# A change to a kernel

A Trainium2 kernel in Tile for eight cores. Each change is traced through the code before it is run; then its result is given, and at the end why.

## The inputs

From the reference program:

~~~python
kernel_name = 'mk_sandwich_d1_jaxref_r4_856e08'
~~~

The reference program's inputs, by name, type and shape, before any split over the cores:

~~~text
L0_attn_hidden_states: bfloat16 [4, 1024, 512]
L0_attn_W_in: bfloat16 [512, 2048]
L0_attn_b_in: bfloat16 [2048]
L0_attn_conv_w: bfloat16 [4, 1024]
L0_attn_conv_b: bfloat16 [1024]
L0_attn_W_x: bfloat16 [1024, 160]
L0_attn_W_dt: bfloat16 [128, 1024]
L0_attn_b_dt: bfloat16 [1024]
L0_attn_W_out: bfloat16 [1024, 512]
L0_attn_b_out: bfloat16 [512]
L0_attn_a_log: bfloat16 [1024, 16]
L0_attn_d_param: bfloat16 [1024]
L0_ffn_SU_ug: bfloat16 [512]
L0_ffn_SU_dp: bfloat16 [2048]
L0_ffn_Wscale_ug: bfloat16 [4096]
L0_ffn_Wscale_dp: bfloat16 [512]
L0_ffn_W_up: bfloat16 [2048, 512]
L0_ffn_W_gate: bfloat16 [2048, 512]
L0_ffn_W_down: bfloat16 [512, 2048]
~~~

## The kernel

This version passes the check below. Lines that stand in the diff are not repeated here, as marked.

~~~python
import numpy as np
import ml_dtypes
from concourse import mybir
import concourse.bass as bass
AF = mybir.ActivationFunctionType
ALU = mybir.AluOpType
BF = mybir.dt.bfloat16
F32 = mybir.dt.float32
G = [list(range(8))]
W8 = ("core_a", "core_b", "hbm")
EPS = 1e-5
def input_shard_spec():
    return {
        "L0_attn_conv_w": (None, W8),
        "L0_attn_conv_b": (W8,),
        "L0_attn_W_x": (W8, None),
        "L0_attn_W_dt": (None, W8),
        "L0_attn_b_dt": (W8,),
        "L0_attn_a_log": (W8, None),
        "L0_attn_d_param": (W8,),
        "L0_ffn_W_up": (W8, None),
        "L0_ffn_W_gate": (W8, None),
        "L0_ffn_W_down": (W8, None),
        "L0_ffn_Wscale_dp": (W8,),
    }
def _had(n):
    h = np.array([[1.0]], dtype=np.float32)
    while h.shape[0] < n:
        h = np.block([[h, h], [h, -h]])
    return h
def kernel(tc, ins, outs):
    nc = tc.nc
    out = outs[0]
    I = {k.split("_", 2)[2]: v for k, v in ins.items()}
    x = I["hidden_states"]
    consts = np.zeros((128, 320), dtype=np.float32)
    consts[:, 0:128] = np.eye(128)
    consts[:, 128:256] = _had(128)
    consts[np.arange(128), 256 + np.arange(128) % 64] = 1.0
    table = nc.inline_tensor(consts.astype(ml_dtypes.bfloat16), name="consts")
    H4 = _had(4)
    pid = nc.sync.partition_id()
    from contextlib import ExitStack
    with ExitStack() as es:
        cp = es.enter_context(tc.sbuf_pool(name="cp", bufs=1))
        wp = es.enter_context(tc.sbuf_pool(name="wp", bufs=2))
        psm = es.enter_context(tc.psum_pool(name="psm", bufs=2))
        psd = es.enter_context(tc.psum_pool(name="psd", bufs=2))
        psy = es.enter_context(tc.psum_pool(name="psy", bufs=1))
        dp = es.enter_context(tc.tile_pool(name="dp", bufs=2, space=bass.MemoryType.DRAM))
# ... lines 51 to 178 stand in the diff
            for r in range(8):
# ... lines 180 to 406 stand in the diff
~~~

## The check

Each version is built for the chip and then run in the instruction-level simulator with its race detector on. The run must end, and the outputs must be finite and agree with the reference within bounds. A version can fail by a data race, a semaphore race, a deadlock, NaN or inf, wrong values, a read of memory that it has not written, or a refusal by the build. The simulator fills memory that was never written with NaN and refuses most reads of bytes that still belong to an earlier tile. Tile gives a tile its slot at its first write; tiles of one tag take their slots in the order in which the code first writes them, while other ready work may be reordered; a deadlock over slots is found when the kernel is built.

## Change 1, to the kernel above

~~~diff
--- before.py
+++ after.py
@@ -51,128 +51,153 @@
         def misc(name, dt=F32, n=512):
             return psm.tile([128, n], dt, name=name, tag="misc")
         cst = cp.tile([128, 320], BF, name="cst")
-        nc.sync.dma_start(out=cst[:], in_=table[:])
+        nc.scalar.dma_start(out=cst[:], in_=table[:])
         ident, had, mask = cst[:, 0:128], cst[:, 128:256], cst[:, 256:320]
         xo = cp.tile([128, 4, 512], BF, name="xo")
-        for h in range(2):
-            nc.sync.dma_start(
-                out=xo[64 * h:64 * h + 64, :, :],
-                in_=x[:, bass.ds(pid * 64 + 512 * h, 64), :].rearrange("b q f -> q b f"),
-            )
-        wi = cp.tile([128, 4, 256], BF, name="wi")
-        for g in range(2):
-            nc.sync.dma_start(
-                out=wi[:, :, 128 * g:128 * g + 128],
-                in_=I["W_in"][:, bass.ds(pid * 128 + 1024 * g, 128)].rearrange("(c p) d -> p c d", p=128),
-            )
-        bi = cp.tile([128, 2], BF, name="bi")
-        for g in range(2):
-            nc.sync.dma_start(out=bi[:, g:g + 1], in_=I["b_in"][bass.ds(pid * 128 + 1024 * g, 128)].rearrange("(p o) -> p o", o=1))
+        for b0, b1 in ((0, 1), (1, 4)):
+            for h in range(2):
+                nc.sync.dma_start(
+                    out=xo[64 * h:64 * h + 64, b0:b1, :],
+                    in_=x[b0:b1, bass.ds(pid * 64 + 512 * h, 64), :].rearrange("b q f -> q b f"),
+                )
+            if b0 == 0:
+                wi = cp.tile([128, 4, 256], BF, name="wi")
+                bi = cp.tile([128, 2], BF, name="bi")
+                for g in range(2):
+                    nc.sync.dma_start(
+                        out=wi[:, :, 128 * g:128 * g + 128],
+                        in_=I["W_in"][:, bass.ds(pid * 128 + 1024 * g, 128)].rearrange("(c p) d -> p c d", p=128),
+                    )
+                for g in range(2):
+                    nc.sync.dma_start(out=bi[:, g:g + 1], in_=I["b_in"][bass.ds(pid * 128 + 1024 * g, 128)].rearrange("(p o) -> p o", o=1))
         vec = cp.tile([128, 7], BF, name="vec")
-        nc.sync.dma_start(out=vec[:, 0:4], in_=I["conv_w"][:, :].rearrange("k d -> d k"))
+        nc.scalar.dma_start(out=vec[:, 0:4], in_=I["conv_w"][:, :].rearrange("k d -> d k"))
         for j, k in enumerate(("conv_b", "b_dt", "d_param")):
-            nc.sync.dma_start(out=vec[:, 4 + j:5 + j], in_=I[k][:].rearrange("(p o) -> p o", o=1))
+            nc.scalar.dma_start(out=vec[:, 4 + j:5 + j], in_=I[k][:].rearrange("(p o) -> p o", o=1))
         wx = cp.tile([128, 160], BF, name="wx")
-        nc.sync.dma_start(out=wx[:], in_=I["W_x"][:, :])
+        nc.scalar.dma_start(out=wx[:], in_=I["W_x"][:, :])
         wdt = cp.tile([128, 128], BF, name="wdt")
         nc.sync.dma_start(out=wdt[:], in_=I["W_dt"][:, :])
         alog = cp.tile([128, 16], BF, name="alog")
         nc.sync.dma_start(out=alog[:], in_=I["a_log"][:, :])
         wo = cp.tile([128, 8, 512], BF, name="wo")
-        nc.sync.dma_start(out=wo[:], in_=I["W_out"][:, :].rearrange("(c p) f -> p c f", p=128))
         bo = cp.tile([1, 512], BF, name="bo")
-        nc.sync.dma_start(out=bo[:], in_=I["b_out"][:].rearrange("(o f) -> o f", o=1))
-        wu = wp.tile([128, 4, 512], BF, name="wu", tag="act", bufs=3)
-        for g, k in enumerate(("W_up", "W_gate")):
-            nc.sync.dma_start(out=wu[:, 2 * g:2 * g + 2, :], in_=I[k][:, :].rearrange("(i p) f -> p i f", p=128))
-        wdn = wp.tile([64, 2048], BF, name="wdn", tag="act", bufs=3)
-        nc.sync.dma_start(out=wdn[:], in_=I["W_down"][:, :])
+        wuwd = wp.tile([128, 4096], BF, name="wuwd", tag="og", bufs=1)
+        wu = wuwd[:, 0:2048].rearrange("p (i f) -> p i f", i=4)
+        wdn = wuwd[0:64, 2048:4096]
         fv = cp.tile([128, 38], BF, name="fv")
-        nc.sync.dma_start(out=fv[:, 0:4], in_=I["SU_ug"][:].rearrange("(c p) -> p c", p=128))
-        nc.sync.dma_start(out=fv[:, 4:20], in_=I["SU_dp"][:].rearrange("(c p) -> p c", p=128))
-        nc.sync.dma_start(out=fv[:, 20:36], in_=I["Wscale_ug"][0:2048].rearrange("(c p) -> p c", p=128))
-        nc.sync.dma_start(out=fv[:, 36:38], in_=I["Wscale_ug"][bass.ds(pid * 256 + 2048, 256)].rearrange("(c p) -> p c", p=128))
         wsd = cp.tile([64, 1], BF, name="wsd")
-        nc.sync.dma_start(out=wsd[:], in_=I["Wscale_dp"][:].rearrange("(p o) -> p o", o=1))
+        def late_loads_1():
+            for g, k in enumerate(("W_up", "W_gate")):
+                nc.sync.dma_start(out=wu[:, 2 * g:2 * g + 2, :], in_=I[k][:, :].rearrange("(i p) f -> p i f", p=128))
+            nc.sync.dma_start(out=fv[:, 36:38], in_=I["Wscale_ug"][bass.ds(pid * 256 + 2048, 256)].rearrange("(c p) -> p c", p=128))
+            nc.sync.dma_start(out=wdn, in_=I["W_down"][:, :])
+            nc.sync.dma_start(out=wsd[:], in_=I["Wscale_dp"][:].rearrange("(p o) -> p o", o=1))
+        def late_loads_2():
+            nc.sync.dma_start(out=fv[:, 0:4], in_=I["SU_ug"][:].rearrange("(c p) -> p c", p=128))
+            nc.sync.dma_start(out=fv[:, 4:20], in_=I["SU_dp"][:].rearrange("(c p) -> p c", p=128))
+            nc.sync.dma_start(out=fv[:, 20:36], in_=I["Wscale_ug"][0:2048].rearrange("(c p) -> p c", p=128))
+            nc.sync.dma_start(out=bo[:], in_=I["b_out"][:].rearrange("(o f) -> o f", o=1))
+            for j in range(4):
+                nc.sync.dma_start(out=wo[:, 2 * j:2 * j + 2, :], in_=I["W_out"][256 * j:256 * j + 256, :].rearrange("(c p) f -> p c f", p=128))
         nhalf = cp.tile([128, 4], F32, name="nhalf")
         nc.vector.memset(nhalf[:], -0.5)
         ones = cp.tile([1, 128], BF, name="ones")
         nc.vector.memset(ones[:], 1.0)
-        def layernorm_stats(src, tag):
-            st = wp.tile([128, 6], F32, name="st", tag=tag + "st")
-            mv = wp.tile([128, 2], F32, name="mv", tag=tag + "mv")
-            ve = wp.tile([128, 1], F32, name="ve", tag=tag + "ve")
-            rs = wp.tile([128, 1], F32, name="rs", tag=tag + "rs")
-            nc.vector.bn_stats(st[:], src)
-            nc.vector.bn_aggr(mv[:], st[:])
-            nc.vector.tensor_scalar(ve[:], mv[:, 1:2], EPS, None, ALU.add)
-            nc.gpsimd.tensor_tensor(rs[:], ve[:], nhalf[:, 0:1], ALU.pow)
-            return mv, rs
-        def ln1(b):
-            mv, rs = layernorm_stats(xo[:, b, :], "l1")
-            xn = wp.tile([128, 512], BF, name="xn", tag="xn", bufs=1)
-            nc.vector.tensor_scalar(xn[:], xo[:, b, :], mv[:, 0:1], rs[:, 0:1], ALU.subtract, ALU.mult)
-            return xn
-        vecf = cp.tile([128, 7], F32, name="vecf")
-        nc.vector.tensor_copy(vecf[:], vec[:])
-        diag = cp.tile([128, 5, 128], BF, name="diag")
-        for j in range(4):
-            nc.vector.tensor_scalar(diag[:, j, :], ident, vecf[:, j:j + 1], None, ALU.mult)
-        nc.vector.tensor_scalar(diag[:, 4, :], ident, vecf[:, 6:7], None, ALU.mult)
-        A = cp.tile([128, 16], F32, name="A")
         hid = [cp.tile([128, 1027], BF, name=f"hid{i}") for i in range(2)]
         for hh in hid:
             nc.vector.memset(hh[:, 0:3], 0.0)
+        pay = cp.tile([128, 256], BF, name="pay")
+        nc.vector.memset(pay[:, 128:256], 0.0)
+        vecf = cp.tile([128, 7], F32, name="vecf")
+        diag = cp.tile([128, 5, 128], BF, name="diag")
+        A = cp.tile([128, 16], F32, name="A")
+        mean1 = cp.tile([128, 4], F32, name="mean1")
+        nmean1 = cp.tile([128, 4], F32, name="nmean1")
+        rstd1 = cp.tile([128, 4], F32, name="rstd1")
         S = {}
-        def phase_a(b):
-            xn = ln1(b)
-            yield
+        W = {}
+        def small(name, n=1):
+            return wp.tile([128, n], F32, name=name, tag=name)
+        def ln1_stats(b0, b1):
+            v1 = small("v1", 4)
+            for b in range(b0, b1):
+                st = small("st", 6)
+                mv = small("mv", 2)
+                nc.vector.bn_stats(st[:], xo[:, b, :])
+                nc.vector.bn_aggr(mv[:], st[:])
+                nc.vector.tensor_copy(mean1[:, b:b + 1], mv[:, 0:1])
+                nc.vector.tensor_scalar(v1[:, b:b + 1], mv[:, 1:2], EPS, None, ALU.add)
+            nc.gpsimd.tensor_tensor(rstd1[:, b0:b1], v1[:, b0:b1], nhalf[:, b0:b1], ALU.pow)
+            nc.vector.tensor_scalar(nmean1[:, b0:b1], mean1[:, b0:b1], -1.0, None, ALU.mult)
+        def collective(key, outs_, sems=1):
+            c = tc.collective(replica_groups=G, shared_outs=[t[:] for t in outs_], sems=sems)
+            S[key] = (c, c.__enter__())
+            return S[key][1]
+        def close(key):
+            S.pop(key)[0].__exit__(None, None, None)
+        def a_norm(b):
+            xn = wp.tile([128, 512], BF, name="xn", tag="xn", bufs=1)
+            nc.vector.tensor_scalar(xn[:], xo[:, b, :], mean1[:, b:b + 1], rstd1[:, b:b + 1], ALU.subtract, ALU.mult)
             pt = psm.tile([128, 4, 128], BF, name="pt", tag="misc")
             for c in range(4):
                 nc.tensor.transpose(pt[:, c, :], xn[:, 128 * c:128 * c + 128], ident)
             xt = wp.tile([128, 4, 128], BF, name="xt", tag="xt", bufs=1)
             nc.scalar.copy(xt[:], pt[:])
-            xg = wp.tile([128, 8, 4, 128], BF, name="xg", tag="xg", bufs=1)
-            with tc.collective(replica_groups=G, shared_outs=[xg[:]], sems=1) as cc:
-                inc = cc.remote_dma_broadcast_einops(
-                    xg[:].rearrange("p r c q -> p r (c q)"), xt[:].rearrange("p c q -> p (c q)"),
-                    remote_sem=cc.sems[0], repeat="R p f -> S p R f")
-                cc.wait_inc(cc.sems[0], inc, acquire=[xg[:]])
-            yield
-            hd = hid[b % 2]
+            S["xt", b] = xt
+        def c1_ready(b):
+            S["xg", b] = wp.tile([128, 8, 4, 128], BF, name="xg", tag="xg", bufs=1)
+            collective("c1", [S["xg", b]])
+        def c1_go(b):
+            cc, xg = S["c1"][1], S["xg", b]
+            inc = cc.remote_dma_broadcast_einops(
+                xg[:].rearrange("p r c q -> p r (c q)"), S.pop(("xt", b))[:].rearrange("p c q -> p (c q)"),
+                remote_sem=cc.sems[0], repeat="R p f -> S p R f")
+            cc.wait_inc(cc.sems[0], inc, acquire=[xg[:]])
+            close("c1")
+        def a_hid(b):
+            hd, xg = hid[b % 2], S["xg", b]
             for h in range(2):
                 ph = misc("ph")
                 for c in range(4):
                     nc.tensor.matmul(ph[:].rearrange("p (r q) -> p r q", r=8), wi[:, c, 0:128],
                                      xg[:, :, c, 64 * h:64 * h + 64], start=c == 0, stop=c == 3)
                 nc.scalar.activation(hd[:, 3 + 512 * h:515 + 512 * h], ph[:], AF.Identity, bias=bi[:, 0:1])
-            yield
-            cv = wp.tile([128, 8, 2, 64], BF, name="cv", tag="cv")
-            sg = wp.tile([128, 1024], BF, name="sg", tag="sg")
+        def a_conv(b):
+            hd = hid[b % 2]
+            cv = S["cv", b] = wp.tile([128, 8, 2, 64], BF, name="cv", tag="cv")
             for h in range(2):
                 pc = misc("pc")
                 for k in range(4):
                     nc.tensor.matmul(pc[:], diag[:, k, :], hd[:, k + 512 * h:k + 512 * h + 512], start=k == 0, stop=k == 3)
                 nc.scalar.activation(cv[:, :, h, :], pc[:].rearrange("p (s q) -> p s q", s=8), AF.Silu, bias=vec[:, 4:5])
-            yield
-            xp = wp.tile([128, 8, 160], BF, name="xp", tag="xp", bufs=1)
-            cvr = cv[:].rearrange("p s h q -> p s (h q)")
+        def a_gate(b):
+            xg = S.pop(("xg", b))
+            sg = S["sg", b] = wp.tile([128, 1024], BF, name="sg", tag="sg")
+            for h in range(2):
+                pg = misc("pg")
+                for c in range(4):
+                    nc.tensor.matmul(pg[:].rearrange("p (r q) -> p r q", r=8), wi[:, c, 128:256],
+                                     xg[:, :, c, 64 * h:64 * h + 64], start=c == 0, stop=c == 3)
+                nc.scalar.activation(sg[:, 512 * h:512 * h + 512], pg[:], AF.Silu, bias=bi[:, 1:2])
+        def a_xp(b):
+            xp = S["xp", b] = wp.tile([128, 8, 160], BF, name="xp", tag="xp", bufs=1)
+            cvr = S["cv", b][:].rearrange("p s h q -> p s (h q)")
             for s0, s1 in ((0, 3), (3, 6), (6, 8)):
                 pp = misc("pp")
                 for s in range(s0, s1):
                     nc.tensor.matmul(pp[:, 160 * (s - s0):160 * (s - s0) + 160], cvr[:, s, :], wx[:], start=True, stop=True)
                 nc.scalar.copy(xp[:, s0:s1, :].rearrange("p s f -> p (s f)"), pp[:, 0:160 * (s1 - s0)])
-            xr = wp.tile([128, 8, 160], BF, name="xr", tag="xr", bufs=1)
-            with tc.collective(replica_groups=G, shared_outs=[xr[:]], sems=1) as cc:
-                inc = cc.remote_dma_broadcast_einops(xr[:], xp[:], remote_sem=cc.sems[0], rearrange="R p S f -> S p R f")
-                cc.wait_inc(cc.sems[0], inc, acquire=[xr[:]])
-            for h in range(2):
-                pg = misc("pg")
-                for c in range(4):
-                    nc.tensor.matmul(pg[:].rearrange("p (r q) -> p r q", r=8), wi[:, c, 128:256],
-                                     xg[:, :, c, 64 * h:64 * h + 64], start=c == 0, stop=c == 3)
-                nc.scalar.activation(sg[:, 512 * h:512 * h + 512], pg[:], AF.Silu, bias=bi[:, 1:2])
-            yield
+        def c2_ready(b):
+            S["xr", b] = wp.tile([128, 8, 160], BF, name="xr", tag="xr", bufs=1)
+            collective("c2", [S["xr", b]])
+        def c2_go(b):
+            cc, xr = S["c2"][1], S["xr", b]
+            inc = cc.remote_dma_broadcast_einops(xr[:], S.pop(("xp", b))[:], remote_sem=cc.sems[0], rearrange="R p S f -> S p R f")
+            cc.wait_inc(cc.sems[0], inc, acquire=[xr[:]])
+            close("c2")
+        def a_red(b):
+            xr = S.pop(("xr", b))
             pr = misc("pr")
             for r in range(8):
                 nc.tensor.matmul(pr[:, 0:128], xr[:, r, 0:128], ident, start=r == 0, stop=r == 7)
@@ -180,227 +205,391 @@
                 nc.tensor.matmul(pr[0:16, 128:256], xr[:, r, 144:160], ident, start=r == 0, stop=r == 7)
             for r in range(8):
                 nc.tensor.matmul(pr[:, 256:272], ident, xr[:, r, 128:144], start=r == 0, stop=r == 7)
-            pay = wp.tile([128, 256], BF, name="pay", tag="pay", bufs=1)
-            nc.vector.memset(pay[:, 128:256], 0.0)
             nc.scalar.copy(pay[:, 0:128], pr[:, 0:128])
             nc.scalar.copy(pay[0:16, 128:256], pr[0:16, 128:256])
-            bd = wp.tile([128, 16, 64], BF, name="bd", tag="bd", bufs=1)
+            bd = S["bd", b] = wp.tile([128, 16, 64], BF, name="bd", tag="xp", bufs=1)
             nc.vector.tensor_tensor(bd[:], pr[:, 256:272, None].to_broadcast([128, 16, 64]),
                                     mask[:, None, :].to_broadcast([128, 16, 64]), ALU.mult)
-            pyg = wp.tile([128, 8, 256], BF, name="pyg", tag="pyg", bufs=1)
-            bdg = [wp.tile([128, 8, 4, 64], BF, name="bdg", tag="bdg", bufs=5) for _ in range(4)]
-            with tc.collective(replica_groups=G, shared_outs=[pyg[:]] + [t[:] for t in bdg], sems=5) as cc:
-                i0 = cc.remote_dma_broadcast_einops(pyg[:], pay[:], remote_sem=cc.sems[0], repeat="R p f -> S p R f")
-                i1 = [cc.remote_dma_broadcast_einops(
-                    bdg[j][:].rearrange("p r n t -> p r (n t)"), bd[:, 4 * j:4 * j + 4, :].rearrange("p n t -> p (n t)"),
-                    remote_sem=cc.sems[1 + j], repeat="R p f -> S p R f") for j in range(4)]
-                cc.wait_inc(cc.sems[0], i0, acquire=[pyg[:]])
-                for j in range(4):
-                    cc.wait_inc(cc.sems[1 + j], i1[j], acquire=[bdg[j][:]])
-            cd = dp.tile([16, 1024], BF, name="cd", tag="cd")
+        def c3_ready(b):
+            S["pyg", b] = wp.tile([128, 8, 256], BF, name="pyg", tag="pyg", bufs=1)
+            S["bdg", b] = [wp.tile([128, 8, 4, 64], BF, name="bdg", tag="bdg", bufs=6) for _ in range(4)]
+            collective("c3", [S["pyg", b]] + S["bdg", b], sems=5)
+        def c3_go(b):
+            cc, pyg, bdg, bd = S["c3"][1], S["pyg", b], S["bdg", b], S.pop(("bd", b))
+            i0 = cc.remote_dma_broadcast_einops(pyg[:], pay[:], remote_sem=cc.sems[0], repeat="R p f -> S p R f")
+            i1 = [cc.remote_dma_broadcast_einops(
+                bdg[j][:].rearrange("p r n t -> p r (n t)"), bd[:, 4 * j:4 * j + 4, :].rearrange("p n t -> p (n t)"),
+                remote_sem=cc.sems[1 + j], repeat="R p f -> S p R f") for j in range(4)]
+            cc.wait_inc(cc.sems[0], i0, acquire=[pyg[:]])
+            for j in range(4):
+                cc.wait_inc(cc.sems[1 + j], i1[j], acquire=[bdg[j][:]])
+            close("c3")
+        def a_cd(b):
+            pyg = S["pyg", b]
+            cd = S["cd", b] = dp.tile([16, 1024], BF, name="cd", tag="cd")
             for h in range(2):
                 nc.sync.dma_start(
                     out=cd[:, 512 * h:512 * h + 512].rearrange("n (r q) -> n r q", r=8),
                     in_=pyg[0:16, :, 128 + 64 * h:192 + 64 * h])
-            cb = []
-            for j in range(8):
-                t = wp.tile([128, 2, 1024], BF, name="cb", tag="cb", bufs=6)
-                nc.sync.dma_start(
-                    out=t[:].rearrange("p n t -> p (n t)"),
-                    in_=cd[2 * j:2 * j + 2, :].rearrange("n t -> (n t)").rearrange("(o f) -> o f", o=1).to_broadcast([128, 2048]))
-                cb.append(t)
-            yield
-            dl = wp.tile([128, 1024], F32, name="dl", tag="dl")
+        def a_cb(b, j):
+            t = S["cb", b, j] = wp.tile([128, 2, 1024], BF, name="cb", tag="cb", bufs=5)
+            nc.sync.dma_start(
+                out=t[:].rearrange("p n t -> p (n t)"),
+                in_=S["cd", b][2 * j:2 * j + 2, :].rearrange("n t -> (n t)").rearrange("(o f) -> o f", o=1).to_broadcast([128, 2048]))
+        def a_delta(b):
+            pyg = S["pyg", b]
+            dl = S["dl", b] = wp.tile([128, 1024], F32, name="dl", tag="dl")
             for h in range(2):
                 pd = misc("pd")
                 nc.tensor.matmul(pd[:].rearrange("p (r q) -> p r q", r=8), wdt[:], pyg[:, :, 64 * h:64 * h + 64], start=True, stop=True)
                 nc.scalar.activation(dl[:, 512 * h:512 * h + 512], pd[:], AF.Softplus, bias=vec[:, 5:6])
-            dx = wp.tile([128, 8, 2, 64], BF, name="dx", tag="dx", bufs=1)
-            nc.vector.tensor_tensor(dx[:].rearrange("p r h q -> p h r q"), dl[:].rearrange("p (h r q) -> p h r q", h=2, r=8),
-                                    cv[:].rearrange("p r h q -> p h r q"), ALU.mult)
-            yield
+        def a_dx(b):
+            dx = S["dx", b] = wp.tile([128, 8, 2, 64], BF, name="dx", tag="dx", bufs=1)
+            nc.vector.tensor_tensor(dx[:].rearrange("p r h q -> p h r q"), S["dl", b][:].rearrange("p (h r q) -> p h r q", h=2, r=8),
+                                    S["cv", b][:].rearrange("p r h q -> p h r q"), ALU.mult)
+        def a_dxt(b):
             px = psm.tile([128, 8, 128], BF, name="px", tag="misc")
-            dxr = dx[:].rearrange("p r h q -> p r (h q)")
+            dxr = S.pop(("dx", b))[:].rearrange("p r h q -> p r (h q)")
             for r in range(8):
                 nc.tensor.transpose(px[:, r, :], dxr[:, r, :], ident)
-            dxt = wp.tile([128, 8, 128], BF, name="dxt", tag="dxt")
+            dxt = S["dxt", b] = wp.tile([128, 8, 128], BF, name="dxt", tag="dxt")
             nc.scalar.copy(dxt[:], px[:])
-            S[b] = (dl, dxt, bdg, cb, cv, sg)
-            yield
-        W = {}
-        def prep_ffn():
-            wos = wp.tile([128, 4, 2, 256], BF, name="wos", tag="act", bufs=3)
+        def p_up_scale():
             wsg = cp.tile([128, 2], F32, name="wsg")
             nc.vector.tensor_scalar(wsg[:], fv[:, 36:38], float(512 ** -0.5), None, ALU.mult)
             for i in range(2):
-                nc.gpsimd.tensor_scalar(wu[:, 2 + i, :], wu[:, 2 + i, :], wsg[:, i:i + 1], None, ALU.mult)
+                nc.vector.tensor_scalar(wu[:, 2 + i, :], wu[:, 2 + i, :], wsg[:, i:i + 1], None, ALU.mult)
+        def p_up_t():
+            wos = S["wos"] = wp.tile([128, 4, 2, 256], BF, name="wos", tag="act", bufs=2)
             for i in range(4):
                 pw = psm.tile([128, 4, 128], BF, name="pw", tag="misc")
                 for c in range(4):
                     nc.tensor.transpose(pw[:, c, :], wu[:, i, 128 * c:128 * c + 128], ident)
                 nc.scalar.copy(wos[:, :, i // 2, 128 * (i % 2):128 * (i % 2) + 128], pw[:])
-            yield
-            wug = cp.tile([128, 8, 4, 2, 256], BF, name="wug")
-            with tc.collective(replica_groups=G, shared_outs=[wug[:]], sems=1) as cc:
-                inc = cc.remote_dma_broadcast_einops(
-                    wug[:].rearrange("p r c g i -> p r (c g i)"), wos[:].rearrange("p c g i -> p (c g i)"),
-                    remote_sem=cc.sems[0], repeat="R p f -> S p R f")
-                cc.wait_inc(cc.sems[0], inc, acquire=[wug[:]])
-            yield
+        def c6_ready():
+            W["wug"] = cp.tile([128, 8, 4, 2, 256], BF, name="wug")
+            collective("c6", [W["wug"]])
+        def c6_go():
+            cc, wug = S["c6"][1], W["wug"]
+            inc = cc.remote_dma_broadcast_einops(
+                wug[:].rearrange("p r c g i -> p r (c g i)"), S.pop("wos")[:].rearrange("p c g i -> p (c g i)"),
+                remote_sem=cc.sems[0], repeat="R p f -> S p R f")
+            cc.wait_inc(cc.sems[0], inc, acquire=[wug[:]])
+            close("c6")
+        def p_dn_scale():
             wsf = cp.tile([64, 1], F32, name="wsf")
             nc.vector.tensor_copy(wsf[:], wsd[:])
-            nc.gpsimd.tensor_scalar(wdn[:], wdn[:], wsf[:, 0:1], None, ALU.mult)
+            nc.vector.tensor_scalar(wdn, wdn, wsf[:, 0:1], None, ALU.mult)
+        def p_dn_t():
             pw = psm.tile([128, 16, 64], BF, name="pw2", tag="misc")
             for c in range(16):
                 nc.tensor.transpose(pw[:, c, :], wdn[:, 128 * c:128 * c + 128], ident[0:64, 0:64])
-            b0 = wp.tile([128, 1024], F32, name="b0", tag="act", bufs=3)
-            b1 = wp.tile([128, 1024], F32, name="b1", tag="act", bufs=3)
+            b0 = S["b0"] = wp.tile([128, 1024], F32, name="b0", tag="act", bufs=2)
             nc.scalar.copy(b0[:], pw[:].rearrange("p c o -> p (c o)"))
-            bb = wp.tile([128, 1024], BF, name="bb", tag="fo")
+        def p_dn_fly(eng):
+            b0 = S.pop("b0")
+            b1 = wp.tile([128, 1024], F32, name="b1", tag="da", bufs=3)
+            bb = S["bb"] = wp.tile([128, 1024], BF, name="bb", tag="fo", bufs=1)
             src, dst = b0, b1
             for s in range(4):
                 hh = 64 << s
                 d = bb if s == 3 else dst
                 sv = src[:].rearrange("p (a two f) -> p a two f", two=2, f=hh)
                 dv = d[:].rearrange("p (a two f) -> p a two f", two=2, f=hh)
-                nc.gpsimd.tensor_tensor(dv[:, :, 0, :], sv[:, :, 0, :], sv[:, :, 1, :], ALU.add)
-                nc.gpsimd.tensor_tensor(dv[:, :, 1, :], sv[:, :, 0, :], sv[:, :, 1, :], ALU.subtract)
+                eng.tensor_tensor(dv[:, :, 0, :], sv[:, :, 0, :], sv[:, :, 1, :], ALU.add)
+                eng.tensor_tensor(dv[:, :, 1, :], sv[:, :, 0, :], sv[:, :, 1, :], ALU.subtract)
                 src, dst = d, src
-                yield
+        def p_dn_h():
             rsc = cp.tile([128, 16], F32, name="rsc")
             nc.vector.tensor_tensor(rsc[:], fv[:, 4:20], fv[:, 20:36], ALU.mult)
             nc.vector.tensor_scalar(rsc[:], rsc[:], float(2.0 ** -10), None, ALU.mult)
-            wdo = wp.tile([128, 16, 64], BF, name="wdo", tag="fo")
+            wdo = S["wdo"] = wp.tile([128, 16, 64], BF, name="wdo", tag="x1", bufs=1)
+            bb = S.pop("bb")
             for h in range(2):
                 ph = misc("phd")
                 nc.tensor.matmul(ph[:], had, bb[:, 512 * h:512 * h + 512], start=True, stop=True)
                 nc.vector.tensor_tensor(wdo[:, 8 * h:8 * h + 8, :], ph[:].rearrange("p (c o) -> p c o", c=8),
                                         rsc[:, 8 * h:8 * h + 8, None].to_broadcast([128, 8, 64]), ALU.mult)
-            wdg = cp.tile([128, 8, 16, 64], BF, name="wdg")
-            with tc.collective(replica_groups=G, shared_outs=[wdg[:]], sems=1) as cc:
-                inc = cc.remote_dma_broadcast_einops(
-                    wdg[:].rearrange("p r c o -> p r (c o)"), wdo[:].rearrange("p c o -> p (c o)"),
-                    remote_sem=cc.sems[0], repeat="R p f -> S p R f")
-                cc.wait_inc(cc.sems[0], inc, acquire=[wdg[:]])
-            yield
+        def c7_ready():
+            W["wdg"] = cp.tile([128, 8, 16, 64], BF, name="wdg")
+            collective("c7", [W["wdg"]])
+        def c7_go():
+            cc, wdg = S["c7"][1], W["wdg"]
+            inc = cc.remote_dma_broadcast_einops(
+                wdg[:].rearrange("p r c o -> p r (c o)"), S.pop("wdo")[:].rearrange("p c o -> p (c o)"),
+                remote_sem=cc.sems[0], repeat="R p f -> S p R f")
+            cc.wait_inc(cc.sems[0], inc, acquire=[wdg[:]])
+            close("c7")
+        def p_hsu():
             suf = cp.tile([128, 8], F32, name="suf")
             nc.vector.tensor_copy(suf[:, 0:4], fv[:, 0:4])
             nc.vector.tensor_scalar(suf[:, 4:8], fv[:, 0:4], -1.0, None, ALU.mult)
-            hsu = cp.tile([128, 8, 128], BF, name="hsu")
+            hsu = W["hsu"] = cp.tile([128, 8, 128], BF, name="hsu")
             for j in range(8):
-                nc.gpsimd.tensor_scalar(hsu[:, j, :], had, suf[:, j:j + 1], None, ALU.mult)
-            W.update(wug=wug, wdg=wdg, hsu=hsu)
-            yield
-        def phase_f(b):
-            yg = S.pop(("yg", b))
-            yr = wp.tile([128, 8, 128], BF, name="yr", tag="yr", bufs=1)
-            with tc.collective(replica_groups=G, shared_outs=[yr[:]], sems=1) as cc:
-                inc = cc.remote_dma_broadcast_einops(yr[:], yg[:], remote_sem=cc.sems[0], rearrange="R p S f -> S p R f")
-                cc.wait_inc(cc.sems[0], inc, acquire=[yr[:]])
-            yield
-            po = misc("po")
+                nc.vector.tensor_scalar(hsu[:, j, :], had, suf[:, j:j + 1], None, ALU.mult)
+        def p_wo():
+            ws = cp.tile([128, 8], F32, name="ws")
+            nc.vector.tensor_reduce(ws[:], wo[:], mybir.AxisListType.X, ALU.add)
+            nc.vector.tensor_scalar(ws[:], ws[:], 1.0 / 512, None, ALU.mult)
+            for r in range(8):
+                nc.vector.tensor_scalar(wo[:, r, :], wo[:, r, :], ws[:, r:r + 1], None, ALU.subtract)
+            bs = cp.tile([1, 1], F32, name="bs")
+            nc.vector.tensor_reduce(bs[:], bo[:], mybir.AxisListType.X, ALU.add)
+            nc.vector.tensor_scalar(bs[:], bs[:], 1.0 / 512, None, ALU.mult)
+            nc.vector.tensor_scalar(bo[:], bo[:], bs[:, 0:1], None, ALU.subtract)
+        def rstd_of(ss, tag):
+            ve = small(tag + "e")
+            rs = small(tag + "r")
+            nc.vector.tensor_scalar(ve[:], ss[:], 1.0 / 512, EPS, ALU.mult, ALU.add)
+            nc.gpsimd.tensor_tensor(rs[:], ve[:], nhalf[:, 0:1], ALU.pow)
+            return rs
+        def c4_ready(b):
+            S["yr", b] = wp.tile([128, 8, 128], BF, name="yr", tag="yr", bufs=1)
+            collective("c4", [S["yr", b]])
+        def c4_go(b):
+            cc, yr = S["c4"][1], S["yr", b]
+            inc = cc.remote_dma_broadcast_einops(yr[:], S.pop(("yg", b))[:], remote_sem=cc.sems[0], rearrange="R p S f -> S p R f")
+            cc.wait_inc(cc.sems[0], inc, acquire=[yr[:]])
+            close("c4")
+        def f_out(b):
+            yr = S.pop(("yr", b))
+            po = S["po", b] = misc("po")
             nc.tensor.matmul(po[:], ones[:], bo[:], start=True, stop=False)
             for r in range(8):
                 nc.tensor.matmul(po[:], yr[:, r, :], wo[:, r, :], start=False, stop=r == 7)
-            mv, rs = layernorm_stats(po[:], "l2")
-            x1 = wp.tile([128, 512], F32, name="x1", tag="x1", bufs=1)
-            nc.vector.tensor_scalar(x1[:], po[:], mv[:, 0:1], rs[:, 0:1], ALU.subtract, ALU.mult)
-            nc.vector.tensor_tensor(x1[:], x1[:], xo[:, b, :], ALU.add)
-            yield
-            mv, rs = layernorm_stats(x1[:], "l3")
-            xm = wp.tile([128, 512], BF, name="xm", tag="xm", bufs=1)
-            nc.vector.tensor_scalar(xm[:], x1[:], mv[:, 0:1], rs[:, 0:1], ALU.subtract, ALU.mult)
+            jk = wp.tile([128, 512], BF, name="jk", tag="sf")
+            ss = small("ss2")
+            nc.scalar.activation(jk[:], po[:], AF.Square, accum_out=ss[:])
+            S["rs2", b] = rstd_of(ss, "l2")
+        def f_x1(b):
+            x1 = S["x1", b] = wp.tile([128, 512], F32, name="x1", tag="x1", bufs=1)
+            nc.vector.scalar_tensor_tensor(x1[:], S.pop(("po", b))[:], S.pop(("rs2", b))[:, 0:1], xo[:, b, :], ALU.mult, ALU.add)
+            jk = wp.tile([128, 512], BF, name="jk", tag="sf")
+            ss = small("ss3")
+            nc.scalar.activation(jk[:], x1[:], AF.Square, bias=nmean1[:, b:b + 1], accum_out=ss[:])
+            S["rs3", b] = rstd_of(ss, "l3")
+        def f_xm(b):
+            xm = wp.tile([128, 512], BF, name="xm", tag="xn", bufs=1)
+            nc.vector.tensor_scalar(xm[:], S["x1", b][:], mean1[:, b:b + 1], S.pop(("rs3", b))[:, 0:1], ALU.subtract, ALU.mult)
             pt = psm.tile([128, 4, 128], BF, name="pt2", tag="misc")
             for c in range(4):
                 nc.tensor.transpose(pt[:, c, :], xm[:, 128 * c:128 * c + 128], ident)
-            xt = wp.tile([128, 4, 128], BF, name="xt2", tag="xt2", bufs=1)
+            xt = S["xt2", b] = wp.tile([128, 4, 128], BF, name="xt2", tag="xt", bufs=1)
             nc.scalar.copy(xt[:], pt[:])
+        def f_had(b):
+            xt = S.pop(("xt2", b))
             ph = misc("phx")
             for k in range(4):
                 for c in range(4):
                     nc.tensor.matmul(ph[:, 128 * k:128 * k + 128], W["hsu"][:, c + (0 if H4[k, c] > 0 else 4), :],
                                      xt[:, c, :], start=c == 0, stop=c == 3)
-            hx = wp.tile([128, 4, 128], BF, name="hx", tag="hx", bufs=1)
+            hx = S["hx", b] = wp.tile([128, 4, 128], BF, name="hx", tag="hx", bufs=1)
             nc.scalar.copy(hx[:], ph[:].rearrange("p (k q) -> p k q", k=4))
-            yield
-            act = wp.tile([128, 16, 128], BF, name="act", tag="act", bufs=3)
-            for grp in range(4):
-                pgu = []
-                for g in (1, 0):
-                    pq = misc("pq")
-                    for j in range(4):
-                        ch = 4 * grp + j
-                        for c in range(4):
-                            nc.tensor.matmul(pq[:, 128 * j:128 * j + 128],
-                                             W["wug"][:, ch // 2, c, g, 128 * (ch % 2):128 * (ch % 2) + 128],
-                                             hx[:, c, :], start=c == 0, stop=c == 3)
-                    pgu.append(pq)
-                sf = wp.tile([128, 512], BF, name="sf", tag="sf")
-                nc.scalar.activation(sf[:], pgu[0][:], AF.Silu)
-                nc.vector.tensor_tensor(act[:, 4 * grp:4 * grp + 4, :].rearrange("p c q -> p (c q)"), pgu[1][:], sf[:], ALU.mult)
-                yield
-            pf = misc("pf")
+            S["act", b] = wp.tile([128, 16, 128], BF, name="act", tag="act", bufs=2)
+        def f_gu(b, grp):
+            hx, act = S["hx", b], S["act", b]
+            pgu = []
+            for g in (1, 0):
+                pq = misc("pq")
+                for j in range(4):
+                    ch = 4 * grp + j
+                    for c in range(4):
+                        nc.tensor.matmul(pq[:, 128 * j:128 * j + 128],
+                                         W["wug"][:, ch // 2, c, g, 128 * (ch % 2):128 * (ch % 2) + 128],
+                                         hx[:, c, :], start=c == 0, stop=c == 3)
+                pgu.append(pq)
+            sf = wp.tile([128, 512], BF, name="sf", tag="sf")
+            nc.scalar.activation(sf[:], pgu[0][:], AF.Silu)
+            nc.vector.tensor_tensor(act[:, 4 * grp:4 * grp + 4, :].rearrange("p c q -> p (c q)"), pgu[1][:], sf[:], ALU.mult)
+        def f_down(b):
+            act = S.pop(("act", b))
+            pf = S["pf", b] = misc("pf")
             for c in range(16):
                 nc.tensor.matmul(pf[:].rearrange("p (r o) -> p r o", r=8), act[:, c, :], W["wdg"][:, :, c, :], start=c == 0, stop=c == 15)
-            mv, rs = layernorm_stats(pf[:], "l4")
-            fo = wp.tile([128, 512], F32, name="fo", tag="fo")
-            nc.vector.tensor_scalar(fo[:], pf[:], mv[:, 0:1], rs[:, 0:1], ALU.subtract, ALU.mult)
-            ob = wp.tile([128, 512], BF, name="ob", tag="ob", bufs=1)
-            nc.vector.tensor_tensor(ob[:], fo[:], x1[:], ALU.add)
-            yield
-            og = wp.tile([128, 8, 512], BF, name="og", tag="xg", bufs=1)
-            with tc.collective(replica_groups=G, shared_outs=[og[:]], sems=1) as cc:
-                inc = cc.remote_dma_broadcast_einops(og[:], ob[:], remote_sem=cc.sems[0], repeat="R p f -> S p R f")
-                cc.wait_inc(cc.sems[0], inc, acquire=[og[:]])
+            st = small("st", 6)
+            mv = S["mv4", b] = small("mv", 2)
+            nc.vector.bn_stats(st[:], pf[:])
+            nc.vector.bn_aggr(mv[:], st[:])
+            ve = small("l4e")
+            rs = S["rs4", b] = small("l4r")
+            nc.vector.tensor_scalar(ve[:], mv[:, 1:2], EPS, None, ALU.add)
+            nc.gpsimd.tensor_tensor(rs[:], ve[:], nhalf[:, 0:1], ALU.pow)
+        def f_ob(b):
+            mv, rs = S.pop(("mv4", b)), S.pop(("rs4", b))
+            fo = wp.tile([128, 512], F32, name="fo", tag="fo", bufs=1)
+            nc.vector.tensor_scalar(fo[:], S.pop(("pf", b))[:], mv[:, 0:1], rs[:, 0:1], ALU.subtract, ALU.mult)
+            ob = S["ob", b] = wp.tile([128, 512], BF, name="ob", tag="ob", bufs=1)
+            nc.vector.tensor_tensor(ob[:], fo[:], S.pop(("x1", b))[:], ALU.add)
+        def c5_ready(b):
+            S["og", b] = wp.tile([128, 8, 512], BF, name="og", tag="og", bufs=1)
+            collective("c5", [S["og", b]])
+        def c5_go(b):
+            cc, og = S["c5"][1], S["og", b]
+            inc = cc.remote_dma_broadcast_einops(og[:], S.pop(("ob", b))[:], remote_sem=cc.sems[0], repeat="R p f -> S p R f")
+            cc.wait_inc(cc.sems[0], inc, acquire=[og[:]])
+            close("c5")
+        def f_store(b):
+            og = S.pop(("og", b))
             for h in range(2):
                 nc.sync.dma_start(
                     out=out[b, 512 * h:512 * h + 512, :].rearrange("(r q) f -> q r f", r=8),
                     in_=og[64 * h:64 * h + 64, :, :])
-            yield
-        def phase_s(b, side):
-            dl, dxt, bdg, cb, cv, sg = S.pop(b)
-            ya = psy.tile([128, 1024], F32, name="ya", tag="ya")
-            for h in range(2):
-                nc.tensor.matmul(ya[:, 512 * h:512 * h + 512].rearrange("p (s q) -> p s q", s=8), diag[:, 4, :], cv[:, :, h, :], start=True, stop=False)
-            for n in range(16):
-                da = wp.tile([128, 1024], F32, name="da", tag="da", bufs=2)
-                nc.scalar.activation(da[:], dl[:], AF.Exp, scale=A[:, n:n + 1])
-                pb = psd.tile([128, 1024], F32, name="pb", tag="pb")
-                for r in range(8):
-                    for h in range(2):
-                        nc.tensor.matmul(pb[:, 512 * h + 64 * r:512 * h + 64 * r + 64],
-                                         dxt[64 * h:64 * h + 64, r, :], bdg[n // 4][64 * h:64 * h + 64, r, n % 4, :], start=True, stop=True)
-                hs = wp.tile([128, 1024], BF, name="hs", tag="hs", bufs=3)
-                nc.vector.tensor_tensor_scan(hs[:], da[:], pb[:], 0.0, ALU.mult, ALU.add)
-                hc = wp.tile([128, 1024], BF, name="hc", tag="hc", bufs=2)
-                nc.gpsimd.tensor_tensor(hc[:], hs[:], cb[n // 2][:, n % 2, :], ALU.mult)
+        def s_exp(g):
+            b, n = divmod(g, 16)
+            da = S["da", g] = wp.tile([128, 1024], F32, name="da", tag="da", bufs=3)
+            nc.scalar.activation(da[:], S["dl", b][:], AF.Exp, scale=A[:, n:n + 1])
+        def s_dbx(g):
+            b, n = divmod(g, 16)
+            pb = S["pb", g] = psd.tile([128, 1024], F32, name="pb", tag="pb")
+            dxt, bdg = S["dxt", b], S["bdg", b]
+            for r in range(8):
                 for h in range(2):
-                    nc.tensor.matmul(ya[:, 512 * h:512 * h + 512], ident, hc[:, 512 * h:512 * h + 512], start=False, stop=n == 15)
-                for _ in range(side[1]):
-                    next(side[0], None)
-            yg = wp.tile([128, 8, 128], BF, name="yg", tag="yg", bufs=1)
+                    nc.tensor.matmul(pb[:, 512 * h + 64 * r:512 * h + 64 * r + 64],
+                                     dxt[64 * h:64 * h + 64, r, :], bdg[n // 4][64 * h:64 * h + 64, r, n % 4, :], start=True, stop=True)
+        def s_scan(g):
+            hs = S["hs", g] = wp.tile([128, 1024], BF, name="hs", tag="hs", bufs=2)
+            nc.vector.tensor_tensor_scan(hs[:], S.pop(("da", g))[:], S.pop(("pb", g))[:], 0.0, ALU.mult, ALU.add)
+        def s_hc(g, eng):
+            b, n = divmod(g, 16)
+            hc = S["hc", g] = wp.tile([128, 1024], BF, name="hc", tag="hc", bufs=2)
+            eng.tensor_tensor(hc[:], S.pop(("hs", g))[:], S["cb", b, n // 2][:, n % 2, :], ALU.mult)
+        def s_sum(g):
+            b, n = divmod(g, 16)
+            if n == 0:
+                ya = S["ya"] = psy.tile([128, 1024], F32, name="ya", tag="ya")
+                for h in range(2):
+                    nc.tensor.matmul(ya[:, 512 * h:512 * h + 512].rearrange("p (s q) -> p s q", s=8), diag[:, 4, :],
+                                     S["cv", b][:, :, h, :], start=True, stop=False)
+            hc = S.pop(("hc", g))
+            for h in range(2):
+                nc.tensor.matmul(S["ya"][:, 512 * h:512 * h + 512], ident, hc[:, 512 * h:512 * h + 512], start=False, stop=n == 15)
+        def s_yg(b):
+            yg = S["yg", b] = wp.tile([128, 8, 128], BF, name="yg", tag="yg", bufs=1)
             nc.vector.tensor_tensor(yg[:].rearrange("p s (h q) -> p h s q", h=2),
-                                    ya[:].rearrange("p (h s q) -> p h s q", h=2, s=8),
-                                    sg[:].rearrange("p (h s q) -> p h s q", h=2, s=8), ALU.mult)
-            S[("yg", b)] = yg
-        def chain(*gs):
-            for g in gs:
-                yield from g
-        def drain(g):
-            for _ in g:
-                pass
-        drain(phase_a(0))
-        nc.scalar.activation(A[:], alog[:], AF.Exp)
-        nc.vector.tensor_scalar(A[:], A[:], -1.0, None, ALU.mult)
-        for b in range(4):
-            gs = []
-            if b < 3:
-                gs.append(phase_a(b + 1))
-            if b == 0:
-                gs.append(prep_ffn())
-            else:
-                gs.append(phase_f(b - 1))
-            g = chain(*gs)
-            phase_s(b, (g, 2 if b == 0 else 1))
-            drain(g)
-        drain(phase_f(3))
+                                    S.pop("ya")[:].rearrange("p (h s q) -> p h s q", h=2, s=8),
+                                    S["sg", b][:].rearrange("p (h s q) -> p h s q", h=2, s=8), ALU.mult)
+        ET = mybir.EngineType
+        with tc.manual_schedule(engines={ET.PE, ET.Activation, ET.DVE, ET.Pool, ET.SP}):
+            late_loads_1()
+            ln1_stats(0, 1)
+            a_norm(0)
+            c1_ready(0)
+            nc.scalar.activation(A[:], alog[:], AF.Exp)
+            c1_go(0)
+            nc.vector.tensor_copy(vecf[:], vec[:])
+            for j in range(5):
+                nc.vector.tensor_scalar(diag[:, j, :], ident, vecf[:, (0, 1, 2, 3, 6)[j]:(1, 2, 3, 4, 7)[j]], None, ALU.mult)
+            nc.vector.tensor_scalar(A[:], A[:], -1.0, None, ALU.mult)
+            ln1_stats(1, 4)
+            p_up_scale()
+            p_dn_scale()
+            a_hid(0)
+            c2_ready(0)
+            a_conv(0)
+            a_xp(0)
+            c2_go(0)
+            late_loads_2()
+            a_gate(0)
+            p_dn_t()
+            p_dn_fly(nc.vector)
+            c3_ready(0)
+            a_red(0)
+            c3_go(0)
+            a_norm(1)
+            p_up_t()
+            a_cd(0)
+            a_delta(0)
+            a_dx(0)
+            a_dxt(0)
+            for j in range(5):
+                a_cb(0, j)
+            s_exp(0)
+            s_exp(1)
+            s_dbx(0)
+            c1_ready(1)
+            c1_go(1)
+            p_dn_h()
+            p_hsu()
+            side = {}
+            def at(g, f, *a):
+                side.setdefault(g, []).append((f, a))
+            at(1, p_wo)
+            for b in range(4):
+                o = 16 * b
+                for j in (5, 6, 7):
+                    at(o + 2 * j - 8, a_cb, b, j)
+                if b < 3:
+                    at(o + 0, a_hid, b + 1)
+                    at(o + 1, a_conv, b + 1)
+                    at(o + 2, a_gate, b + 1)
+                    at(o + 3, a_xp, b + 1)
+                    at(o + 3, c2_ready, b + 1)
+                    at(o + 4, c2_go, b + 1)
+                    at(o + 6, a_red, b + 1)
+                    at(o + 7, c3_ready, b + 1)
+                    at(o + 8, c3_go, b + 1)
+                    at(o + 9, a_cd, b + 1)
+                    at(o + 10, a_delta, b + 1)
+                    at(o + 11, a_dx, b + 1)
+                    at(o + 12, a_dxt, b + 1)
+                    for j in range(5):
+                        at(o + (10, 11, 12, 14, 16)[j], a_cb, b + 1, j)
+                    if b < 2:
+                        at(o + 8, a_norm, b + 2)
+                        at(o + 9, c1_ready, b + 2)
+                        at(o + 10, c1_go, b + 2)
+                if b == 0:
+                    at(o + 11, c6_ready)
+                    at(o + 12, c6_go)
+                    at(o + 14, c7_ready)
+                    at(o + 15, c7_go)
+                if b < 3:
+                    f = o + 16
+                    at(f + 1, s_yg, b)
+                    at(f + 1, c4_ready, b)
+                    at(f + 2, c4_go, b)
+                    at(f + 4, f_out, b)
+                    at(f + 5, f_x1, b)
+                    at(f + 6, f_xm, b)
+                    at(f + 7, f_had, b)
+                    at(f + 9, f_gu, b, 0)
+                    at(f + 10, f_gu, b, 1)
+                    at(f + 11, f_gu, b, 2)
+                    at(f + 12, f_gu, b, 3)
+                    at(f + 13, f_down, b)
+                    at(f + 14, f_ob, b)
+                    at(f + 14, c5_ready, b)
+                    at(f + 15, c5_go, b)
+                    at(f + 17, f_store, b)
+            def run(g):
+                for f, a in side.pop(g, []):
+                    f(*a)
+            for g in range(64):
+                if g + 2 < 64:
+                    s_exp(g + 2)
+                if g + 1 < 64:
+                    s_dbx(g + 1)
+                s_scan(g)
+                s_hc(g, nc.vector if g == 63 else nc.gpsimd)
+                if g > 0 and g % 16 != 1:
+                    s_sum(g - 1)
+                run(g)
+                if g % 16 == 1:
+                    s_sum(g - 1)
+            s_sum(63)
+            for g in sorted(side):
+                run(g)
+            c4_ready(3)
+            s_yg(3)
+            c4_go(3)
+            f_out(3)
+            f_x1(3)
+            f_xm(3)
+            f_had(3)
+            for grp in range(4):
+                f_gu(3, grp)
+            c5_ready(3)
+            f_down(3)
+            f_ob(3)
+            c5_go(3)
+            f_store(3)
~~~

### Trace

1. Hunks in order.
 - Loads: `cst`, `vec`, `wx` move to `nc.scalar`. `xo` loads are split `((0, 1), (1, 4))`. `wu` and `wdn` become parts of `wuwd` in tag `og`. Late loads become functions.
 - cp tiles added: `pay`, `mean1`, `nmean1`, `rstd1`, `ws`, `bs`.
 - Generators become step functions. Each collective becomes a `_ready` and a `_go`.
 - Tags change: `bdg` 5 to 6, `cb` 6 to 5, `act` 3 to 2, `da` 2 to 3, `hs` 3 to 2, `fo` 2 to 1. `bd` moves into `xp`, `b1` into `da`, `wdo` into `x1`, `xm` into `xn`, `xt2` into `xt`, `og` out of `xg`.
 - Norms 2 and 3 use centred weights, Square and `accum_out`.
 - Everything from `late_loads_1()` on runs under `tc.manual_schedule`, with a table `at(g, f, ...)` over 64 scan steps.

2. SBUF space, bytes per partition. New wp: og 8192, small tags 11·64=704, xn and xt 2048, xg 8192, cv and sg 8192, xp and xr 5120, pyg 4096, bdg 24576, cb 20480, dl 8192, dx 2048, dxt 4096, act 8192, da 12288, fo 2048, x1 2048, yr 2048, sf 2048, hx and ob 2048, hs and hc 8192, yg 2048: 136896. New cp: large tiles 73984 with `hid` padded, small ones about 672. Total about 211552, against about 208 KiB. The old total by the same sum is about 211712, so the new one is smaller. PSUM: misc 2, pb 4, ya 2, exactly 8 banks as before.

3. Loads. `pid` comes from `nc.sync`, and every load with `pid` stays on `nc.sync`; the scalar loads use static addresses. `wi` and `bi` are created in the pass `b0 == 0`, before any use. No source is cast, as before. `xo` columns 0 and 1..3 cover all four batches. `ln1_stats(0, 1)` reads only column 0 and `ln1_stats(1, 4)` the rest; `v1[:, b0:b1]` reads only columns just written. `rstd1` and `mean1` column b are written before `a_norm(b)`. No unwritten byte is read.

4. `wuwd`: `wu` is columns 0..2047, `wdn` partitions 0..63 of columns 2048..4095. `p_dn_t` transposes with `ident[0:64, 0:64]`, so the unwritten lower half is not read. Last reads are in `p_dn_t` and `p_up_t`; `c5_ready(0)` at g=30 is the next `og`. Later: store(0) at 33 before ready(1) at 46; store(1) at 49 before ready(2) at 62; store(2) at 65, in the leftover loop, before `c5_ready(3)`. Closed.

5. Can the fixed order lock over a slot? Each new tile is safe if the reader that frees its slot stands earlier.
 - `da`, 3: `s_exp(g + 2)` needs da(g-1), read by scan(g-1), the trip before. `b1` frees within DVE's `p_dn_fly`, before scan(0).
 - `pb`, 2: `s_dbx(g + 1)` needs scan(g-1). Earlier.
 - `hc`, 2: at g=17, hc(17) needs s_sum(15), issued at g=16. hc(18) at g=18 needs s_sum(16), issued at the end of 17. At g=1, hc(0) and hc(1) hold both slots and s_sum(0) follows.
 - `hs`, 2: hs(g) needs hc(g-2). Earlier.

6. `cb`, 5 slots, with o = 16b. cb(b,j) is last read at o+2j+1. cb(b,5) at o+2 needs cb0, done o+1; cb6 at o+4 needs o+3; cb7 at o+6 needs o+5. For the next batch: j=0 at o+10 needs cb3 (o+7); 1 at o+11 needs cb4 (o+9); 2 at o+12 needs cb5 (o+11); 3 at o+14 needs cb6 (o+13); 4 at o+16 needs cb7 (o+15). Every read finds its tile already issued: cb(b+1,4) is read at o+24.

7. `bdg`, 6 slots: four belong to b, two are free. At o+7 `c3_ready(b+1)` needs two more. `s_dbx(o+7)`, the last reader of `bdg[1]`, runs at g=o+6, so bdg[0] and bdg[1] are finished. That makes exactly four. This is the tightest count, and it holds; with b=0 it is g=7 and dbx(7) at g=6.

8. Single-slot tags. `xp`: xp(b+1) o+3, sent o+4; bd o+6, sent o+8. `xt`: f_xm o+6 to f_had o+7; a_norm o+8 to c1_go o+10. `xg`: a_gate(b+1) at o+2 before c1_ready(b+2) at o+9. `x1`: `wdo` sent at 15, x1(0) at 21; x1(b) runs f+5 to f+14. `fo`: `bb` is read in `p_dn_h` before the loop. `act`, 2: b0, wos (sent at 12), act(0) first written at 25. `yg`: sent at f+2, next written at f+17. `pyg`, `yr` and `xr` have their readers before the next ready. `sg(b+1)` at o+2 needs `s_yg(b-1)` at o+1. `ya`: at g=17 `s_yg(0)` runs in `run(g)`, then `s_sum(16)` opens the new one.

9. `misc`, 2 banks, is held across steps by `po` (f+4 to f+5) and `pf` (f+13 to f+14). At f+4 the list also has `c2_go` and a `cb` load, and at f+13 no misc user; one bank would be free anyway. `f_gu` takes two and its readers follow directly. No backward wait is found.

10. Do two collectives overlap, which could confuse semaphores or contexts? Windows within 16 steps: c4 1–2, c2 3–4, c3 7–8, c1 9–10, c6 11–12 (b=0 only), c7 14–15 (b=0), c5 14–15 (from g=30). They are disjoint; before the loop and in the tail each closes before the next opens, and order is the same on all cores. Every ready precedes its go, and the go needs only earlier producers. The internals of `tc.collective` are not printed.

11. Values. `p_wo` subtracts from each row of `wo` its mean over 512, and likewise from `bo`, so each row of `po` has mean near zero and `ss/512` is its variance. It runs at g=1; first use is g=20. `x1` then has the mean of `xo`, so Square with `nmean1` as bias gives norm 3's variance, and `f_xm` subtracts `mean1`. EPS is added after the division by 512. Extra error is one bf16 rounding of weights. `p_dn_fly` ping-pongs b0, b1, b0, b1, bb as before.

12. Operands. `scalar_tensor_tensor` in `f_x1` has one PSUM tensor (`po`) and `xo` in SBUF; the Trainium skill allows one tensor input from PSUM on VectorE. The scan, `s_yg` and `f_gu` also have one. Pool work (`pow`, `hc`) touches SBUF only. The two pointer scalars in each `tensor_scalar` are both fp32. `accum_out` and the reductions land in fp32.

13. `pay` is now one tile: partitions 16..127 of columns 128..255 keep the zero memset, the rest is rewritten by `a_red`. `a_red(b+1)` follows `c3_go(b)` by many steps, and the write-after-read is tracked. Accesses to `cd` are tracked likewise. Closed.

14. No fault is found. The riskiest access is the remote write of the next `bdg` tiles, closed by `s_dbx(o+7)` at g=o+6 standing before `at(o + 7, c3_ready, b + 1)`. What remains open is the builder's handling of split collective contexts under a manual order. The forecast is a pass.

Verdict before the run: it passes the check (chance of passing: 82 in 100).

### Result

The version passed the check.

## Why change 1 passed

A near version deadlocked:

~~~text
concourse.bass_interp.DeadlockException: Deadlock detected!
Tile bdg_769 (needed by I-770, InstRemoteDMABroadcastHostgenTriggerAnt from kernel.py::135) is waiting for a slot of tag 'bdg' (without tag= or offset=, a tile's tag is its name) of pool 'wp' (bufs=5); all of that tag's slots are held by bdg_323, bdg_324, bdg_766, bdg_767, bdg_768.
Tile hs_860 (needed by I-861, InstTensorScalarPtr from kernel.py::451) is waiting for a slot of tag 'hs' (without tag= or offset=, a tile's tag is its name) of pool 'wp' (bufs=2); all of that tag's slots are held by hs_791, hs_826.
If the tiles on a line above must be live at the same time, raise bufs= for their tag or give some of them another tag.
[cut]
~~~

From that version to this one:

~~~diff
--- before.py
+++ after.py
@@ -208,10 +208,10 @@
             nc.scalar.copy(pay[:, 0:128], pr[:, 0:128])
             nc.scalar.copy(pay[0:16, 128:256], pr[0:16, 128:256])
-            bd = S["bd", b] = wp.tile([128, 16, 64], BF, name="bd", tag="bd", bufs=1)
+            bd = S["bd", b] = wp.tile([128, 16, 64], BF, name="bd", tag="xp", bufs=1)
             nc.vector.tensor_tensor(bd[:], pr[:, 256:272, None].to_broadcast([128, 16, 64]),
                                     mask[:, None, :].to_broadcast([128, 16, 64]), ALU.mult)
         def c3_ready(b):
             S["pyg", b] = wp.tile([128, 8, 256], BF, name="pyg", tag="pyg", bufs=1)
-            S["bdg", b] = [wp.tile([128, 8, 4, 64], BF, name="bdg", tag="bdg", bufs=5) for _ in range(4)]
+            S["bdg", b] = [wp.tile([128, 8, 4, 64], BF, name="bdg", tag="bdg", bufs=6) for _ in range(4)]
             collective("c3", [S["pyg", b]] + S["bdg", b], sems=5)
         def c3_go(b):
@@ -370,10 +370,10 @@
             S["rs3", b] = rstd_of(ss, "l3")
         def f_xm(b):
-            xm = wp.tile([128, 512], BF, name="xm", tag="xm", bufs=1)
+            xm = wp.tile([128, 512], BF, name="xm", tag="xn", bufs=1)
             nc.vector.tensor_scalar(xm[:], S["x1", b][:], mean1[:, b:b + 1], S.pop(("rs3", b))[:, 0:1], ALU.subtract, ALU.mult)
             pt = psm.tile([128, 4, 128], BF, name="pt2", tag="misc")
             for c in range(4):
                 nc.tensor.transpose(pt[:, c, :], xm[:, 128 * c:128 * c + 128], ident)
-            xt = S["xt2", b] = wp.tile([128, 4, 128], BF, name="xt2", tag="xt2", bufs=1)
+            xt = S["xt2", b] = wp.tile([128, 4, 128], BF, name="xt2", tag="xt", bufs=1)
             nc.scalar.copy(xt[:], pt[:])
         def f_had(b):
@@ -527,6 +527,6 @@
                     at(o + 4, c2_go, b + 1)
                     at(o + 6, a_red, b + 1)
-                    at(o + 6, c3_ready, b + 1)
-                    at(o + 7, c3_go, b + 1)
+                    at(o + 7, c3_ready, b + 1)
+                    at(o + 8, c3_go, b + 1)
                     at(o + 9, a_cd, b + 1)
                     at(o + 10, a_delta, b + 1)
~~~

The tightest place is the slot count of tag `bdg`. `c3_ready` needs four new tiles while the four of the running batch are still being read. Here `bufs=6` leaves two free. `s_dbx(g + 1)` runs before `run(g)`, so at `at(o + 7, c3_ready, b + 1)` the reads up to n = 8 are issued, which frees `bdg[0]` and `bdg[1]` (n = 0 to 7). Two plus two is four.

The near version has `bufs=5`, and its `c3_ready` stands at `o + 6`. The waiting trigger comes from there: line 135 of the message is `S[key] = (c, c.__enter__())` in `collective`. One slot is free and `s_dbx(o+7)` has freed two more, so only three slots can come free before it. Its message shows this: `bdg_769` waits while bdg_323, bdg_324 and bdg_766 to bdg_768 hold all five, likely two old tiles and three new ones. The next slot needs `s_dbx` for n = 11, issued at g = o+10. On PE that stands behind `s_sum` for n = 8, which needs an `hc` on Pool, likely queued behind the waiting trigger. `hs_860` is likely the scan stopped behind the same Pool queue.

The rule comes from the code and the message: under a fixed order, a reader that frees a slot, and whose engine queue waits on the requesting one, must stand before the tile that takes it. Sharing `xp`, `xn` and `xt` saves 2048 + 1024 + 1024 = 4096 bytes, exactly the sixth `bdg` slot.

The trace in hindsight. The forecast was right. Step 7 decided it: six slots, four in use, two freed by g=o+6, "exactly four" for the next batch; the near version's deadlock confirms that this is where it breaks. The sums recount: 136896 + 73984 + 672 = 211552, and the near version totals the same. Step 8's shared tags, which pay for the sixth slot, also hold: `bd` at o+6 follows the send of `xp` at o+4, and `f_had` at o+7 precedes `a_norm` at o+8. Step 10 rested on the internals of `tc.collective`, which are not printed. The pass settles step 14's doubt about split contexts under the manual order for the check, not for a chip."}

To carry over. When a fixed schedule prefetches the next batch's tiles into a shared tag, count at the exact step the free slots plus those whose last reader already stands earlier, and compare with the tiles requested. Where that reader stands later, check whether its engine queue waits on the requesting one.
